# A change to a kernel

A Trainium2 kernel in raw Bass. Each change is traced through the code before it is run; then its result is given, and at the end why.

## The inputs

From the reference program:

~~~python
kernel_name = 'mk_seq_postln_d1_jaxref_r8_047b36'
_drawn_inputs = setup_inputs
def setup_inputs(seed: int=0):
    np.random.seed(seed)
    _w = jnp.asarray
    def _L0_attn_setup():
        import jax, jax.numpy as jnp
        import numpy as np
        B, T, C = (4, 256, 128)
        NH = 16
        HS = C // NH
        key = jax.random.key(seed)
        k1, k2, k3, k4, k5 = jax.random.split(key, 5)
        s_in = 1.0 / np.sqrt(C)
        x = jax.random.normal(k1, (B, T, C), dtype=jnp.float32)
        w_attn = jax.random.normal(k2, (C, 3 * C), dtype=jnp.float32) * s_in
        b_attn = jnp.zeros((3 * C,), dtype=jnp.float32)
        w_proj = jax.random.normal(k3, (C, C), dtype=jnp.float32) * s_in
        b_proj = jnp.zeros((C,), dtype=jnp.float32)
        return {'x': x, 'w_attn': w_attn, 'b_attn': b_attn, 'w_proj': w_proj, 'b_proj': b_proj}
    _L0_attn_in = _L0_attn_setup()
    def _L0_ffn_setup():
        import jax, jax.numpy as jnp
        import numpy as np
        DIM = 128
        def _reference_tuple_inner(x, W_r, W_k, W_v, mu_r, mu_k):
            B, T, C = x.shape
            x_prev = jnp.concatenate([jnp.zeros((B, 1, C), x.dtype), x[:, :-1, :]], axis=1)
            xr = mu_r * x + (1.0 - mu_r) * x_prev
            xk = mu_k * x + (1.0 - mu_k) * x_prev
            r = jax.nn.sigmoid(jnp.einsum('btc,dc->btd', xr, W_r))
            k = jnp.einsum('btc,dc->btd', xk, W_k)
            k_act = jnp.square(jax.nn.relu(k))
            out = r * jnp.einsum('btc,dc->btd', k_act, W_v)
            new_state = x[:, -1, :]
            return (out, new_state)
        key = jax.random.key(seed)
        ks = jax.random.split(key, 6)
        B, T, C = (8, 256, DIM)
        x = jax.random.normal(ks[0], (B, T, C), dtype=jnp.float32)
        s = 1.0 / np.sqrt(C)
        W_r = jax.random.uniform(ks[1], (C, C), jnp.float32, -s, s)
        W_k = jax.random.uniform(ks[2], (C, C), jnp.float32, -s, s)
        W_v = jax.random.uniform(ks[3], (C, C), jnp.float32, -s, s)
        mu_r = jax.random.uniform(ks[4], (C,), jnp.float32)
        mu_k = jax.random.uniform(ks[5], (C,), jnp.float32)
        return {'x': x, 'W_r': W_r, 'W_k': W_k, 'W_v': W_v, 'mu_r': mu_r, 'mu_k': mu_k}
    _L0_ffn_in = _L0_ffn_setup()
    _d = {'L0_attn_x': _L0_attn_in['x'], 'L0_attn_w_attn': _L0_attn_in['w_attn'], 'L0_attn_b_attn': _L0_attn_in['b_attn'], 'L0_attn_w_proj': _L0_attn_in['w_proj'], 'L0_attn_b_proj': _L0_attn_in['b_proj'], 'L0_ffn_W_r': _L0_ffn_in['W_r'], 'L0_ffn_W_k': _L0_ffn_in['W_k'], 'L0_ffn_W_v': _L0_ffn_in['W_v'], 'L0_ffn_mu_r': _L0_ffn_in['mu_r'], 'L0_ffn_mu_k': _L0_ffn_in['mu_k']}
    _x0 = _d['L0_attn_x']
    _d['L0_attn_x'] = jax.random.normal(jax.random.fold_in(jax.random.key(seed), 1), (8, 512, 128), dtype=_x0.dtype)
    del _x0
    return _d
def setup_inputs(seed=0):
    import zlib
    import numpy as np
    out = dict(_drawn_inputs(seed))
    spreads = {'L0_attn_b_attn': (0.0, 0.1), 'L0_attn_b_proj': (0.0, 0.1)}
    factors = {'L0_ffn_W_r': 3.02, 'L0_ffn_mu_r': 6.064}
    for name, (base, spread) in spreads.items():
        noise = np.random.default_rng([zlib.crc32(name.encode()), seed]).standard_normal(out[name].shape)
        drawn = base * np.exp(spread * noise) if base else spread * noise
        out[name] = jnp.asarray(drawn.astype(out[name].dtype))
    for name, factor in factors.items():
        out[name] = (out[name] * factor).astype(out[name].dtype)
    return out
~~~

## The kernel

This version passes the check below. Parts that the changes do not touch are left out, as marked.

~~~python
from contextlib import ExitStack
import concourse.bass as bass
from concourse import mybir
F32 = mybir.dt.float32
BF16 = mybir.dt.bfloat16
U32 = mybir.dt.uint32
ALU = mybir.AluOpType
ACT = mybir.ActivationFunctionType
AX_X = mybir.AxisListType.X
P = 128
NB, T, C = 8, 512, 128
NH = 16
HD = C // NH
NT = T // P
HG = 4
SLOTS = NH // HG
SCALE = float(HD) ** -0.5
EPS = 1e-5
LOWEST = -3.4e38
MASKED = -1e30
Q_PARTS = (0, 0, 0, 1, 1, 2)
K_PARTS = (0, 1, 2, 0, 1, 0)
MAX_ROW = len(Q_PARTS) * HD
PAIRS = SLOTS // 2
VW = 32
PCOL = (0, 512, 1024, 896)
# ... lines 27 to 29 left out
EX_FILLS = [[(2 * p + h, t) for h, t in fill] for p in range(HG // 2) for fill in EX_PAIR]
MX_FILLS = [[(2 * p + h, t) for h, t in fill] for p in range(HG // 2) for fill in MX_PAIR]
EX_UNITS, MX_UNITS = len(EX_FILLS), len(MX_FILLS)
# ... lines 33 to 52 stand in the diff
        n[SHARED_BANK[name]] += 1
        at[-1, name] = n[SHARED_BANK[name]]
    for b in range(NB):
        for name in SHARED_ORDER:
            prev_missing = b == 0 and name in ("Y1", "ynT", "proj", "x1T", "kT", "r", "kv")
# ... lines 58 to 63 left out
        at[NB, name] = n[SHARED_BANK[name]]
    return at
SHARED_USES = shared_uses()
LOOP_FROM, LOOP_TO = 2, 6
# ... lines 68 to 70 left out
    first = SHARED_USES[LOOP_FROM, name]
    per = SHARED_USES[LOOP_FROM + 1, name] - first
    return (b - LOOP_FROM) * per + first
def wait(eng, sem, value):
    if not isinstance(value, int) or value > 0:
        eng.wait_ge(sem, value)
# ... lines 77 to 80 left out
def block_kernel(nc, x, w_attn, b_attn, w_proj, b_proj, W_r, W_k, W_v, mu_r, mu_k, out):
    with ExitStack() as ctx:
        def sb(name, shape, dt=F32):
            return ctx.enter_context(nc.sbuf_tensor(name, shape, dt))
        def sem(name):
            return ctx.enter_context(nc.semaphore(name))
        ident = sb("ident", [P, P])
# ... lines 88 to 91 left out
        zero_b = sb("zero_b", [2 * NH, T], BF16)
# ... lines 93 to 95 left out
        w_o = sb("w_o", [P, C])
        w_ffn = sb("w_ffn", [P, 3, C])
        w_ffnT = sb("w_ffnT", [P, 3, C])
# ... lines 99 to 104 left out
        mu = [sb(f"mu{i}", [P, 1]) for i in range(2)]
        mu_rest = [sb(f"mu_rest{i}", [P, 1]) for i in range(2)]
        exponent = sb("exponent", [P, NT])
        x_in = [sb(f"x_in{i}", [P, NT, C]) for i in range(2)]
        x_res = [sb(f"x_res{i}", [P, NT, C]) for i in range(2)]
        xT = sb("xT", [P, T])
        q_part = sb("q_part", [P, 3, T], BF16)
        k_part = sb("k_part", [P, 3, T], BF16)
        q_rest = sb("q_rest", [P, T])
        k_rest = sb("k_rest", [P, T])
        q_st = [sb(f"q_st{i}", [P, NH, T], BF16) for i in range(2)]
        k_st = [sb(f"k_st{i}", [P, NH, T], BF16) for i in range(2)]
        vals = [sb(f"vals{i}", [P, NT, NH, VW]) for i in range(2)]
        yn = sb("yn", [P, NT, C])
        ynT = sb("ynT", [P, T])
        h1 = sb("h1", [P, NT, C])
        x1 = sb("x1", [P, NT, C])
        mix_cur = [sb(f"mix_cur{i}", [P, T]) for i in range(2)]
        mix_prev = [sb(f"mix_prev{i}", [P, T]) for i in range(2)]
        mixT = [sb(f"mixT{i}", [P, T]) for i in range(2)]
        gate = sb("gate", [P, NT, C])
        relu = sb("relu", [P, T])
        kact = sb("kact", [P, T])
        gated = sb("gated", [P, NT, C])
        h2 = sb("h2", [P, NT, C])
        o_sb = sb("o_sb", [P, NT, C])
        stats = [sb(f"stats{i}", [P, NT, 6]) for i in range(2)]
        mv = [sb(f"mv{i}", [P, NT, 2]) for i in range(2)]
        var_eps = [sb(f"var_eps{i}", [P, NT]) for i in range(2)]
        rstd = [sb(f"rstd{i}", [P, NT]) for i in range(2)]
# ... lines 135 to 140 left out
        rden = sb("rden", [P, NT, HG, 2])
        def bank_of(name):
            return ctx.enter_context(nc.psum_tensor(name, [P, T], F32))
        mx_ps = [bank_of(f"mx_ps{i}") for i in range(MX_BANKS)]
        ex_ps = [bank_of(f"ex_ps{i}") for i in range(EX_BANKS)]
        pv_ps = bank_of("pv_ps")
# ... lines 147 to 153 left out
        consts_v = sem("consts_v")
        ones_stacked = [sem(f"ones_stacked{i}") for i in range(2)]
        q_stacked, k_stacked = sem("q_stacked"), sem("k_stacked")
# ... lines 157 to 161 left out
        pv_done, yT_done, rden_done = sem("pv_done"), sem("yT_done"), sem("rden_done")
# ... lines 163 to 165 left out
        mid = [sem("q_mid"), sem("k_mid")]
        low = [sem("q_low"), sem("k_low")]
        xres_ready = sem("xres_ready")
        bn = [sem("bn1"), sem("bn2")]
        mean_var = [sem("mean_var1"), sem("mean_var2")]
        var_ready = [sem("var_ready1"), sem("var_ready2")]
        rstd_ready = [sem("rstd_ready1"), sem("rstd_ready2")]
        x1_done, o_done, h2_done = sem("x1_done"), sem("o_done"), sem("h2_done")
# ... lines 174 to 179 stand in the diff
        Q_DMAS = 16 * (len(Q_PARTS) + 1)
        K_DMAS = 16 * len(K_PARTS)
        def fixed(b):
            return isinstance(b, int)
        def has_prev(b):
            return not fixed(b) or b >= 1
        def has_next(b):
            return not fixed(b) or b <= NB - 2
        def exists(b, g):
            return not fixed(b) or 0 <= SLOTS * b + g < NB * SLOTS
        def over_sequences(eng, body):
# ... lines 191 to 195 left out
            for b in range(LOOP_TO, NB):
                body(b, b % 2)
        def wait_full(eng, name, b):
            i = SHARED_BANK[name]
            wait(eng, sh_full[i], shared_use(name, b))
# ... lines 201 to 219 stand in the diff
                sp.dma_start(q_st[par][MAX_ROW:MAX_ROW + 2, first::SLOTS, :],
                             m_rows[:, :]).then_inc(rows_stacked, 16)
            def store(b):
                wait(sp, o_done, b * NT + NT)
                sp.dma_start(out_d[b], o_sb[:, :, :]).then_inc(stored, 16)
# ... lines 225 to 230 left out
            for w, wd in enumerate((W_r, W_k, W_v)):
                sp.dma_start(w_ffn[:, w, :], wd).then_inc(w_loaded, 16)
            sp.dma_start(w_o[:, :], w_proj).then_inc(w_loaded, 16)
            sp.dma_start(b_v[:, :], b_attn[2 * C:3 * C].rearrange("(p a) -> p a", a=1)).then_inc(vecs_loaded, 16)
            sp.dma_start(b_o[:, :], b_proj.partition_broadcast(P)).then_inc(vecs_loaded, 16)
            for i, m in enumerate((mu_r, mu_k)):
# ... lines 237 to 250 stand in the diff
                    if g == 0:
                        if not fixed(b) or b >= 2:
                            wait_read(sp, "proj", b - 1)
                        sp.dma_start(x_res[par][:, :, :], x_d[b]).then_inc(xres_loaded[par], 16)
                    if exists(b, g + 1):
# ... lines 256 to 263 left out
                    elif g == 1 and has_next(b):
                        for which in range(2):
                            stack(which, 2, b + 1, 1 - par)
                    if g == 2 and (not fixed(b) or b >= 2):
                        store(b - 2)
                    if g == 3 and (not fixed(b) or b + 2 < NB):
                        wait_read(sp, "xT", b - 1)
# ... lines 271 to 278 stand in the diff
            def bank(name, b):
                i = SHARED_BANK[name]
                wait(pe, sh_read[i], shared_use(name, b) - 1)
                return sh_ps[i], sh_full[i]
            def transpose4(name, b, src):
                ps, full = bank(name, b)
                for t in range(NT):
                    last = pe.transpose(ps[:, t * P:(t + 1) * P], src(t), ident[:, :])
                last.then_inc(full, 1)
            def product4(name, b, lhs, rhs):
                ps, full = bank(name, b)
                for t in range(NT):
                    last = mm(ps[:, t * P:(t + 1) * P], lhs[:, t * P:(t + 1) * P], rhs, start=True, stop=True)
# ... lines 292 to 354 left out
            def attention_transposed(step_b):
                wait_read(pe, "Y1", step_b)
                transpose4("ynT", step_b, lambda t: yn[:, t, :])
            def project(step_b):
                wait_read(pe, "ynT", step_b)
                product4("proj", step_b, ynT, w_o[:, :])
            def x1_transposed(step_b, b):
                wait(pe, x1_done, b * NT + NT)
                transpose4("x1T", step_b, lambda t: x1[:, t, :])
            def ffn_in(step_b, b):
                wait(pe, mixed, b * 2 + 1)
                product("kT", step_b, w_ffnT[:, 1, :], mixT[1][:, :])
            def ffn_gate(step_b, b):
                wait(pe, mixed, b * 2 + 2)
                product4("r", step_b, mixT[0], w_ffnT[:, 0, :])
            def ffn_out(step_b, b):
                wait(pe, kact_done, b + 1)
                product4("kv", step_b, kact, w_ffnT[:, 2, :])
# ... lines 373 to 378 left out
            pe.wait_ge(w_loaded, 64)
            ps, full = bank("wT", -1)
# ... lines 381 to 387 stand in the diff
            pe.wait_ge(ones_stacked[0], 16)
            for u in range(MX_UNITS):
# ... lines 390 to 395 left out
            def body(b, par):
                for g in range(SLOTS):
                    for step in range(STEPS):
# ... lines 399 to 405 left out
                        if step in PV_AT and exists(b, g - 1):
                            if g:
# ... lines 408 to 452 stand in the diff
                ps, read = wait_full(act, name, b)
                act.activation(dst, ps[0:dst.shape[0], 0:cols], ACT.Copy).then_inc(read, 1)
            def exps(b, g, u):
                if u == 0:
                    wait(act, pv_done, b * SLOTS + (g - 1))
                wait(act, ex_full, b * (SLOTS * EX_UNITS) + (g * EX_UNITS + u + 1))
                src = ex_ps[u % EX_BANKS][:, :]
                (h, t), *more = EX_FILLS[u]
                if (h + 1, t) in more:
                    src = src.rearrange("p (h q) -> p h q", h=2)
                    dst = probs[g % 2][:, h:h + 2, PCOL[t]:PCOL[t] + T - t * P]
# ... lines 464 to 469 left out
            def sums(b, j):
                wait(act, pv_done, b * SLOTS + (2 * j + 2))
                if j == 1:
                    wait_full(act, "Y0", b)
                elif has_prev(b):
                    wait_full(act, "Y1", b)
                act.activation(yT[:, :], pv_ps[:, :], ACT.Copy).then_inc(yT_done, 1)
            q_and_k = (("q", q_part, q_rest, b_q), ("k", k_part, k_rest, b_k))
            def highs(i, step_b, b):
                name, part, _, bias = q_and_k[i]
                wait(act, (q_stacked, k_stacked)[i], b * (Q_DMAS, K_DMAS)[i])
                ps, _ = wait_full(act, name, step_b)
                act.activation(part[:, 0, :], ps[:, :], ACT.Identity, bias=bias[:, 0:1]).then_inc(high[i], 1)
            def mids(i, step_b, b):
                name, part, rest, _ = q_and_k[i]
                wait_read(act, name, step_b)
                act.activation(part[:, 1, :], rest[:, :], ACT.Copy).then_inc(mid[i], 1)
# ... lines 487 to 503 left out
            def rectify(step_b):
                ps, read = wait_full(act, "kT", step_b)
                act.activation(relu[:, :], ps[:, :], ACT.Relu).then_inc(read, 1)
            def gates(step_b):
                ps, read = wait_full(act, "r", step_b)
                act.activation(gate[:, :, :], ps[:, :].rearrange("p (t c) -> p t c", t=NT), ACT.Tanh, scale=0.5
                               ).then_inc(read, 1)
# ... lines 511 to 514 left out
            mids(0, -1, 0)
            mids(1, -1, 0)
            act.wait_ge(consts_g, 12)
            values(-1, 0, 0)
# ... lines 519 to 562 stand in the diff
                filled = b * (SLOTS * MX_UNITS) + (g * MX_UNITS + u + 1)
# ... lines 564 to 572 left out
                src = mx_ps[u % MX_BANKS][:, 0:n * heads].rearrange("p (h k) -> p h k", h=heads)
# ... lines 574 to 582 left out
            def rests(i, step_b, b):
                name, part, rest, bias = (("q", q_part, q_rest, b_q), ("k", k_part, k_rest, b_k))[i]
                wait(dve, high[i], b + 1)
                wait(dve, low[i], b)
                ps, read = wait_full(dve, name, step_b)
                dve.scalar_tensor_tensor(out=rest[:, :], in0=ps[:, :], scalar=bias[:, 0:1], in1=part[:, 0, :],
                                         op0=ALU.add, op1=ALU.subtract).then_inc(read, 1)
            def normalise(name, step_b, b, j):
# ... lines 591 to 593 left out
                dve.reciprocal(r, y[:, :, 2 * HD:2 * HD + 2]).then_inc(rden_done, 1)
                wait(dve, rden_done, b * PAIRS + (j + 1))
                if j == 0 and has_prev(b):
                    wait_full(dve, "ynT", step_b)
# ... lines 598 to 613 stand in the diff
                wait(dve, xres_ready, b + 1)
                wait(dve, x1_done, b * NT)
# ... lines 616 to 648 stand in the diff
                dve.tensor_scalar(mu_rest[i][:, :], mu[i][:, :], -1.0, 1.0, ALU.mult, ALU.add).then_inc(consts_v, 1)
            dve.wait_ge(b_qk_loaded, 32)
            rests(0, -1, 0)
            rests(1, -1, 0)
            dve.memset(q_st[1][:, :, :].bitcast(U32), 0).then_inc(consts_v, 1)
# ... lines 654 to 660 left out
            def body(b, par):
                for g in range(SLOTS):
                    for step in range(STEPS):
                        if exists(b, g + 2):
                            if g < 2:
# ... lines 666 to 690 stand in the diff
                        else:
# ... lines 692 to 705 stand in the diff
                wait_apart(pool, exp_done, b * (SLOTS * EX_UNITS) + (g * EX_UNITS + 5 * pair + 5), passed_g)
                for t in range(NT):
# ... lines 708 to 717 stand in the diff
                                   b_out[:, :].unsqueeze(1).to_broadcast([P, NT, C]), ALU.add).then_inc(xres_ready, 1)
            def deviations(i, b):
                wait(pool, mean_var[i], b * NT + NT)
                wait_apart(pool, (x1_done, o_done)[i], b * NT, passed_g)
# ... lines 722 to 734 stand in the diff
                    pool.memset(dst[:, :, s, 2 * HD + s:2 * HD + s + 1], 1.0).then_inc(consts_g, 1)
            def squares(step_b):
                wait_read(pool, "kT", step_b)
                pool.tensor_tensor(kact[:, :], relu[:, :], relu[:, :], ALU.mult).then_inc(kact_done, 1)
# ... lines 739 to 755 left out
            pool.affine_select(out=mask_wide[:, T - P:T], in_=mask_wide[:, T - P:T], compare_op=ALU.is_ge,
                               fill=MASKED, base=0, pattern=[[-1, P]], channel_multiplier=1).then_inc(mask_ready, 1)
# ... lines 758 to 764 stand in the diff
            ones_column(1)
            pool.memset(exponent[:, :], -0.5).then_inc(consts_g, 1)
            for i in range(2):
# ... lines 768 to 795 stand in the diff
    import numpy as _np
# ... lines 797 to 810 left out
~~~

## The check

Each version is built for the chip and then run in the instruction-level simulator with its race detector on. The run must end, and the outputs must be finite and agree with the reference within bounds. A version can fail by a data race, a semaphore race, a deadlock, NaN or inf, wrong values, a read of memory that it has not written, or a refusal by the build. The simulator fills memory that was never written with NaN and refuses most reads of bytes that still belong to an earlier tile.

## Change 1, to the kernel above

~~~diff
--- before.py
+++ after.py
@@ -33,20 +33,25 @@
 STEPS = MX_UNITS
 EX_AT = {p * len(MX_PAIR) + i: p * len(EX_PAIR) + i for p in range(HG // 2) for i in range(len(EX_PAIR))}
 PV_AT = {2: 0, 4: 1, 6: 2, 8: 3}
+PE_AT = {"maxT0": 2, "maxT1": 15, "maxT2": 26, "maxT3": 39, "xT": 3, "q": 7, "k": 9, "v": 22, "Y0": 35,
+         "Y1": 12, "ynT": 16, "proj": 20, "x1T": 30, "kT": 38, "r": 41, "kv": 44}
+ACT_AT = {"maxT0": 3, "maxT1": 16, "maxT2": 27, "maxT3": 40, "xT": 5, "q": 8, "k": 12, "q_mid": 13, "k_mid": 15,
+          "v": 23, "sums0": 33, "sums1": 10, "ynT": 18, "share0": 31, "share1": 32, "share2": 34, "share3": 36,
+          "kT": 39, "r": 42}
+DVE_AT = {"Y0": 37, "Y1": 14, "q": 10, "k": 13, "add1": 21, "stats1": 22, "stats1b": 23, "aggregates1": 24,
+          "norm1": 27, "norm1b": 28, "gated": 45, "add2": 45, "stats2": 46, "stats2b": 47, "aggregates2": 0,
+          "norm2": 3, "norm2b": 4}
+POOL_AT = {"deviations2": 0, "residual": 0, "q_low": 3, "k_low": 3, "deviations1": 6, "mix1": 7, "mix0": 9,
+           "squares": 9}
 MX_BANKS = 3
 EX_BANKS = 2
 def head_of(g, h):
     return h * SLOTS + g
-SHARED_ORDER = (
-    "maxT0 xT q k Y1 "
-    "ynT maxT1 proj "
-    "x1T maxT2 v Y0 kT "
-    "r maxT3 kv"
-).split()
+SHARED_ORDER = sorted(PE_AT, key=PE_AT.get)
 HEAD_ORDER = "xT q k v wT bp maxT3".split()
-TAIL_ORDER = "Y1 ynT proj x1T kT r kv".split()
-SHARED_BANK = dict.fromkeys("maxT0 q Y1 maxT1 x1T Y0 r kv wT".split(), 0) | \
-    dict.fromkeys("xT k ynT proj maxT2 v kT maxT3 bp".split(), 1)
+TAIL_ORDER = ["Y1"]
+SHARED_BANK = dict.fromkeys("maxT0 q Y1 maxT1 proj maxT2 Y0 maxT3 kv wT".split(), 0) | \
+    dict.fromkeys("xT k ynT v x1T kT r bp".split(), 1)
 def shared_uses():
     n, at = [0, 0], {}
     for name in HEAD_ORDER:
@@ -174,6 +179,12 @@
         key_shares, mixed = sem("key_shares"), sem("mixed")
         kact_done = sem("kact_done")
         stored = sem("stored")
+        yn_half, ynT_half, proj_half = sem("yn_half"), sem("ynT_half"), sem("proj_half")
+        ynT_copied, h1_half, x1T_half = sem("ynT_copied"), sem("h1_half"), sem("x1T_half")
+        prev_half, mixed_half, kT_half = sem("prev_half"), sem("mixed_half"), sem("kT_half")
+        relu_half = sem("relu_half")
+        kact_half, r_half, gate_half = sem("kact_half"), sem("r_half"), sem("gate_half")
+        kv_half, gated_half, h2_half = sem("kv_half"), sem("gated_half"), sem("h2_half")
         passed_v, passed_g, passed_s = sem("passed_v"), sem("passed_g"), sem("passed_s")
         x_d = x.rearrange("b (t p) c -> b p t c", p=P)
         out_d = out.rearrange("b (t p) c -> b p t c", p=P)
@@ -201,19 +212,26 @@
             return sh_ps[i], sh_read[i]
         def wait_read(eng, name, b):
             wait(eng, sh_read[SHARED_BANK[name]], shared_use(name, b))
+        ynT_ps = x1T_ps = kv_ps = [mx_ps[0], ex_ps[0]]
+        proj_ps = kT_ps = [mx_ps[1], ex_ps[1]]
+        r_ps = [mx_ps[2], pv_ps]
+        HALF = T // 2
+        half_tiles = lambda half: range(half * NT // 2, (half + 1) * NT // 2)
+        half_cols = lambda half: slice(half * HALF, (half + 1) * HALF)
+        in_bank = lambda t: slice(t * P % HALF, t * P % HALF + P)
         block = ctx.enter_context(nc.Block())
         @block.sync
         def _(sp):
             def stack(which, part, b, par):
                 if part == 0:
                     wait_apart(sp, exp_done, (b - 1) * (SLOTS * EX_UNITS), passed_s)
+                if which == 0 and part == 0:
+                    sp.dma_start(q_st[par][MAX_ROW:MAX_ROW + 2, :, :], zero_b[:, :]).then_inc(q_stacked, 16)
                 st, part_of, sem_of = ((q_st[par], q_part, q_stacked), (k_st[par], k_part, k_stacked))[which]
                 wait(sp, (high, mid, low)[part][which], b + 1)
                 for band, band_part in enumerate((Q_PARTS, K_PARTS)[which]):
                     if band_part == part:
                         sp.dma_start(st[band * HD:(band + 1) * HD, :, :], part_of[:, part, :]).then_inc(sem_of, 16)
-                if which == 0 and part == 0:
-                    sp.dma_start(st[MAX_ROW:MAX_ROW + 2, :, :], zero_b[:, :]).then_inc(q_stacked, 16)
             def stack_maxima(b, par, g, step_b, name):
                 wait_read(sp, name, step_b)
                 first = head_of(g, 0)
@@ -237,14 +255,14 @@
                 sp.dma_start(mu[i][:, :], m.rearrange("(p a) -> p a", a=1)).then_inc(vecs_loaded, 16)
             sp.wait_ge(consts_g, 5)
             sp.dma_start(k_st[0][MAX_ROW:MAX_ROW + 2, :, :], neg_one[:, :]).then_inc(ones_stacked[0], 16)
-            sp.wait_ge(consts_v, 1)
+            sp.wait_ge(consts_v, 4)
             for part in range(3):
                 for which in range(2):
                     stack(which, part, 0, 0)
             sp.dma_start(x_in[1][:, :, :], x_d[1]).then_inc(xin_loaded[1], 16)
             sp.wait_ge(consts_g, 13)
             sp.dma_start(k_st[1][MAX_ROW:MAX_ROW + 2, :, :], neg_one[:, :]).then_inc(ones_stacked[1], 16)
-            sp.wait_ge(consts_v, 7)
+            sp.wait_ge(consts_v, 8)
             stack_maxima(0, 0, 0, -1, "maxT3")
             def body(b, par):
                 for g in range(SLOTS):
@@ -271,8 +289,12 @@
                         sp.dma_start(x_in[par][:, :, :], x_d[b + 2]).then_inc(xin_loaded[par], 16)
             over_sequences(sp, body)
             store(NB - 2)
-            store(NB - 1)
-            sp.wait_ge(stored, 16 * NB)
+            for half in range(2):
+                tiles = half_tiles(half)
+                sp.wait_ge(o_done, (NB - 1) * NT + tiles.stop)
+                sp.dma_start(out_d[NB - 1][:, tiles.start:tiles.stop, :], o_sb[:, tiles.start:tiles.stop, :]
+                             ).then_inc(stored, 16)
+            sp.wait_ge(stored, 16 * (NB + 1))
         @block.tensor
         def _(pe):
             mm = pe.matmul
@@ -381,7 +403,7 @@
             for w in range(3):
                 last = pe.transpose(ps[:, w * P:(w + 1) * P], w_ffn[:, w, :], ident[:, :])
             last.then_inc(full, 1)
-            pe.wait_ge(consts_v, 4)
+            pe.wait_ge(consts_v, 5)
             ps, full = bank("bp", -1)
             mm(ps[:, 0:C], b_v_wide[:, :], w_o[:, :], start=True, stop=True).then_inc(full, 1)
             pe.wait_ge(consts_g, 9)
@@ -408,45 +430,69 @@
                                 weighted_values(b, par, g - 1, PV_AT[step])
                             else:
                                 weighted_values(b - 1, 1 - par, SLOTS - 1, PV_AT[step])
-                        if step == 3 and exists(b, g + 1):
+                        at = g * STEPS + step
+                        if at == PE_AT[f"maxT{g}"] and exists(b, g + 1):
                             max_transposed(f"maxT{g}", b, b, g + 1)
-                        if (g, step) == (2, 10):
+                        if at == PE_AT["Y0"]:
                             back_to_rows("Y0", b, b, 0)
                         if has_next(b):
-                            if (g, step) == (0, 4):
+                            if at == PE_AT["xT"]:
                                 x_transposed(b, b + 1, 1 - par)
-                            elif (g, step) == (0, 6):
+                            if at == PE_AT["q"]:
                                 queries(b)
-                            elif (g, step) == (0, 8):
+                            if at == PE_AT["k"]:
                                 keys(b)
-                            elif (g, step) == (2, 7):
+                            if at == PE_AT["v"]:
                                 values(b)
                         if has_prev(b):
-                            if (g, step) == (0, 10):
+                            if at == PE_AT["Y1"]:
                                 back_to_rows("Y1", b, b - 1, 1)
-                            elif (g, step) == (1, 1):
+                            if at == PE_AT["ynT"]:
                                 attention_transposed(b)
-                            elif (g, step) == (1, 4):
+                            if at == PE_AT["proj"]:
                                 project(b)
-                            elif (g, step) == (2, 2):
+                            if at == PE_AT["x1T"]:
                                 x1_transposed(b, b - 1)
-                            elif (g, step) == (2, 11):
+                            if at == PE_AT["kT"]:
                                 ffn_in(b, b - 1)
-                            elif (g, step) == (3, 1):
+                            if at == PE_AT["r"]:
                                 ffn_gate(b, b - 1)
-                            elif (g, step) == (3, 5):
+                            if at == PE_AT["kv"]:
                                 ffn_out(b, b - 1)
             over_sequences(pe, body)
             last_b = NB - 1
             for t in range(NT):
                 weighted_values(last_b, last_b % 2, SLOTS - 1, t)
             back_to_rows("Y1", NB, last_b, 1)
-            attention_transposed(NB)
-            project(NB)
-            x1_transposed(NB, last_b)
-            ffn_in(NB, last_b)
-            ffn_gate(NB, last_b)
-            ffn_out(NB, last_b)
+            for half in range(2):
+                pe.wait_ge(yn_half, half + 1)
+                for t in half_tiles(half):
+                    last = pe.transpose(ynT_ps[half][:, in_bank(t)], yn[:, t, :], ident[:, :])
+                last.then_inc(ynT_half, 1)
+            for half in range(2):
+                pe.wait_ge(ynT_copied, half + 1)
+                for t in half_tiles(half):
+                    last = mm(proj_ps[half][:, in_bank(t)], ynT[:, t * P:(t + 1) * P], w_o[:, :], start=True, stop=True)
+                last.then_inc(proj_half, 1)
+            for half in range(2):
+                pe.wait_ge(x1_done, last_b * NT + half_tiles(half).stop)
+                for t in half_tiles(half):
+                    last = pe.transpose(x1T_ps[half][:, in_bank(t)], x1[:, t, :], ident[:, :])
+                last.then_inc(x1T_half, 1)
+            for half in range(2):
+                cols = half_cols(half)
+                pe.wait_ge(mixed_half, 2 * half + 1)
+                mm(kT_ps[half][:, 0:HALF], w_ffnT[:, 1, :], mixT[1][:, cols], start=True, stop=True).then_inc(kT_half, 1)
+                pe.wait_ge(mixed_half, 2 * half + 2)
+                for t in half_tiles(half):
+                    last = mm(r_ps[half][:, in_bank(t)], mixT[0][:, t * P:(t + 1) * P], w_ffnT[:, 0, :],
+                              start=True, stop=True)
+                last.then_inc(r_half, 1)
+                pe.wait_ge(kact_half, half + 1)
+                for t in half_tiles(half):
+                    last = mm(kv_ps[half][:, in_bank(t)], kact[:, t * P:(t + 1) * P], w_ffnT[:, 2, :],
+                              start=True, stop=True)
+                last.then_inc(kv_half, 1)
         @block.scalar
         def _(act):
             def copy(name, b, dst, cols=T):
@@ -519,44 +565,60 @@
             copy("wT", -1, w_ffnT[:, :, :].rearrange("p w c -> p (w c)"), 3 * C)
             max_rows("maxT3", -1, 0)
             act.wait_ge(consts_g, 16)
-            act.wait_ge(consts_v, 6)
+            act.wait_ge(consts_v, 7)
             def body(b, par):
                 for g in range(SLOTS):
                     for step in range(STEPS):
                         if step in EX_AT:
                             exps(b, g, EX_AT[step])
-                        if step == 4 and exists(b, g + 1):
+                        at = g * STEPS + step
+                        if at == ACT_AT[f"maxT{g}"] and exists(b, g + 1):
                             max_rows(f"maxT{g}", b, b * SLOTS + (g + 1))
-                        if (g, step) == (2, 9):
+                        if at == ACT_AT["sums0"]:
                             sums(b, 0)
+                        if at == ACT_AT["sums1"] and has_prev(b):
+                            sums(b - 1, 1)
                         if has_next(b):
-                            if (g, step) == (0, 5):
+                            if at == ACT_AT["xT"]:
                                 copy("xT", b, xT[:, :])
-                            elif (g, step) in ((0, 7), (0, 9)):
-                                highs((step - 7) // 2, b, b + 1)
-                            elif (g, step) in ((0, 10), (1, 1)):
-                                mids(g, b, b + 1)
-                            elif (g, step) == (2, 8):
+                            for i, name in enumerate(("q", "k")):
+                                if at == ACT_AT[name]:
+                                    highs(i, b, b + 1)
+                                if at == ACT_AT[f"{name}_mid"]:
+                                    mids(i, b, b + 1)
+                            if at == ACT_AT["v"]:
                                 values(b, b + 1, 1 - par)
                         if has_prev(b):
-                            if (g, step) == (0, 9):
-                                sums(b - 1, 1)
-                            elif (g, step) == (1, 2):
+                            if at == ACT_AT["ynT"]:
                                 copy("ynT", b, ynT[:, :])
-                            elif g == 2 and step in (3, 5, 6, 7):
-                                share((3, 5, 6, 7).index(step), b, b - 1)
-                            elif (g, step) == (3, 0):
+                            for i in range(4):
+                                if at == ACT_AT[f"share{i}"]:
+                                    share(i, b, b - 1)
+                            if at == ACT_AT["kT"]:
                                 rectify(b)
-                            elif (g, step) == (3, 2):
+                            if at == ACT_AT["r"]:
                                 gates(b)
             over_sequences(act, body)
             last_b = NB - 1
             sums(last_b, 1)
-            copy("ynT", NB, ynT[:, :])
-            for i in range(4):
-                share(i, NB, last_b)
-            rectify(NB)
-            gates(NB)
+            for half in range(2):
+                cols = half_cols(half)
+                act.wait_ge(ynT_half, half + 1)
+                act.activation(ynT[:, cols], ynT_ps[half][:, 0:HALF], ACT.Copy).then_inc(ynT_copied, 1)
+            for half in range(2):
+                first, n = (1, HALF) if half == 0 else (HALF + 1, HALF - 1)
+                act.wait_ge(x1T_half, half + 1)
+                for i in (1, 0):
+                    act.activation(mix_prev[i][:, first:first + n], x1T_ps[half][:, 0:n], ACT.Copy,
+                                   scale=mu_rest[i][:, 0:1]).then_inc(prev_half, 1)
+            for half in range(2):
+                tiles, cols = half_tiles(half), half_cols(half)
+                act.wait_ge(kT_half, half + 1)
+                act.activation(relu[:, cols], kT_ps[half][:, 0:HALF], ACT.Relu).then_inc(relu_half, 1)
+                act.wait_ge(r_half, half + 1)
+                act.activation(gate[:, tiles.start:tiles.stop, :],
+                               r_ps[half][:, 0:HALF].rearrange("p (t c) -> p t c", c=C), ACT.Tanh, scale=0.5
+                               ).then_inc(gate_half, 1)
         @block.vector
         def _(dve):
             def reduce_maxima(b, g, u):
@@ -598,16 +660,17 @@
                 dst = yn[:, :, :].rearrange("p t (h g d) -> p (t h) g d", h=HG, d=HD)[:, :, 2 * j:2 * j + 2, :]
                 dve.tensor_tensor(dst, y[:, :, 0:2 * HD].rearrange("p i (s d) -> p i s d", s=2),
                                   r.unsqueeze(3).to_broadcast([P, NT * HG, 2, HD]), ALU.mult).then_inc(read, 1)
-            def statistics(i, b, src):
+            def statistics(i, b, src, tiles):
+                for t in tiles:
+                    dve.bn_stats(stats[i][:, t, :], src[:, t, :]).then_inc(bn[i], 1)
+            def aggregates(i, b):
                 wait(dve, rstd_ready[i], b)
-                for t in range(NT):
-                    dve.bn_stats(stats[i][:, t, :], src[:, t, :]).then_inc(bn[i], 1)
                 wait_apart(dve, bn[i], b * NT + NT, passed_v)
                 for t in range(NT):
                     dve.bn_aggr(mv[i][:, t, :], stats[i][:, t, :]).then_inc(mean_var[i], 1)
-            def normed(i, b, src, dst, done):
+            def normed(i, b, src, dst, done, tiles):
                 wait(dve, rstd_ready[i], b + 1)
-                for t in range(NT):
+                for t in tiles:
                     dve.tensor_scalar(dst[:, t, :], src[:, t, :], mv[i][:, t, 0:1], rstd[i][:, t:t + 1],
                                       ALU.subtract, ALU.mult).then_inc(done, 1)
             def attention_added(step_b, b, par):
@@ -616,33 +679,39 @@
                 ps, read = wait_full(dve, "proj", step_b)
                 dve.tensor_tensor(h1[:, :, :], ps[:, :].rearrange("p (t c) -> p t c", t=NT), x_res[par][:, :, :],
                                   ALU.add).then_inc(read, 1)
-            def attention_statistics(step_b, b):
+            def attention_statistics(step_b, b, tiles=range(NT)):
                 wait_read(dve, "proj", step_b)
-                statistics(0, b, h1)
-            def attention_normed(step_b, b):
+                statistics(0, b, h1, tiles)
+            def attention_aggregates(b):
+                aggregates(0, b)
+            def attention_normed(step_b, b, tiles=range(NT)):
                 wait(dve, h2_done, b)
-                normed(0, b, h1, x1, x1_done)
-            def ffn_added(step_b, b):
+                normed(0, b, h1, x1, x1_done, tiles)
+            def ffn_gated(step_b, b):
                 wait(dve, o_done, b * NT)
                 ps, read = wait_full(dve, "kv", step_b)
                 wait_read(dve, "r", step_b)
                 dve.scalar_tensor_tensor(out=gated[:, :, :], in0=gate[:, :, :], scalar=1.0,
                                          in1=ps[:, :].rearrange("p (t c) -> p t c", t=NT),
                                          op0=ALU.add, op1=ALU.mult).then_inc(read, 1)
+            def ffn_added(step_b, b):
                 wait_read(dve, "kv", step_b)
                 dve.scalar_tensor_tensor(out=h2[:, :, :], in0=gated[:, :, :], scalar=0.5, in1=x1[:, :, :],
                                          op0=ALU.mult, op1=ALU.add).then_inc(h2_done, 1)
-            def ffn_statistics(b):
+            def ffn_statistics(b, tiles=range(NT)):
                 wait(dve, h2_done, b + 1)
-                statistics(1, b, h2)
-            def ffn_normed(b):
+                statistics(1, b, h2, tiles)
+            def ffn_aggregates(b):
+                aggregates(1, b)
+            def ffn_normed(b, tiles=range(NT)):
                 wait(dve, stored, b * 16)
-                normed(1, b, h2, o_sb, o_done)
-            dve.memset(q_st[0][:, :, :].bitcast(U32), 0).then_inc(consts_v, 1)
+                normed(1, b, h2, o_sb, o_done, tiles)
+            dve.memset(q_st[0][:, 0:NH // 2, :].bitcast(U32), 0).then_inc(consts_v, 1)
             dve.wait_ge(w_in_loaded, 16)
             for i, w in enumerate((w_q, w_k)):
                 dve.tensor_copy(w[:, :].rearrange("p (d h) -> p d h", d=HD),
                                 w_in[:, i * C:(i + 1) * C].rearrange("p (h d) -> p d h", d=HD)).then_inc(consts_v, 1)
+            dve.memset(q_st[0][:, NH // 2:NH, :].bitcast(U32), 0).then_inc(consts_v, 1)
             dve.wait_ge(vecs_loaded, 64)
             dve.tensor_copy(b_v_wide[:, :], b_v[:, 0:1].to_broadcast([P, P])).then_inc(consts_v, 1)
             for i in range(2):
@@ -666,25 +735,43 @@
                                 reduce_maxima(b, g + 2, step)
                             else:
                                 reduce_maxima(b + 1, g - 2, step)
-                        if (g, step) == (2, 11):
+                        at = g * STEPS + step
+                        if at == DVE_AT["Y0"]:
                             normalise("Y0", b, b, 0)
-                        if has_next(b) and (g, step) in ((0, 8), (0, 10)):
-                            rests((step - 8) // 2, b, b + 1)
-                        if (g, step) == (0, 3) and (not fixed(b) or b >= 2):
-                            ffn_normed(b - 2)
+                        if has_next(b):
+                            for i, name in enumerate(("q", "k")):
+                                if at == DVE_AT[name]:
+                                    rests(i, b, b + 1)
+                        if not fixed(b) or b >= 2:
+                            if at == DVE_AT["aggregates2"]:
+                                ffn_aggregates(b - 2)
+                            if at == DVE_AT["norm2"]:
+                                ffn_normed(b - 2, (0, 1))
+                            if at == DVE_AT["norm2b"]:
+                                ffn_normed(b - 2, (2, 3))
                         if has_prev(b):
-                            if (g, step) == (0, 11):
+                            if at == DVE_AT["Y1"]:
                                 normalise("Y1", b, b - 1, 1)
-                            elif (g, step) == (1, 5):
+                            if at == DVE_AT["add1"]:
                                 attention_added(b, b - 1, 1 - par)
-                            elif (g, step) == (1, 6):
-                                attention_statistics(b, b - 1)
-                            elif (g, step) == (2, 0):
-                                attention_normed(b, b - 1)
-                            elif (g, step) == (3, 6):
+                            if at == DVE_AT["stats1"]:
+                                attention_statistics(b, b - 1, (0, 1))
+                            if at == DVE_AT["stats1b"]:
+                                attention_statistics(b, b - 1, (2, 3))
+                            if at == DVE_AT["aggregates1"]:
+                                attention_aggregates(b - 1)
+                            if at == DVE_AT["norm1"]:
+                                attention_normed(b, b - 1, (0, 1))
+                            if at == DVE_AT["norm1b"]:
+                                attention_normed(b, b - 1, (2, 3))
+                            if at == DVE_AT["gated"]:
+                                ffn_gated(b, b - 1)
+                            if at == DVE_AT["add2"]:
                                 ffn_added(b, b - 1)
-                            elif (g, step) == (3, 8):
-                                ffn_statistics(b - 1)
+                            if at == DVE_AT["stats2"]:
+                                ffn_statistics(b - 1, (0, 1))
+                            if at == DVE_AT["stats2b"]:
+                                ffn_statistics(b - 1, (2, 3))
                     if exists(b, g + 2):
                         if g < 2:
                             max_parts(b, g + 2, f"maxT{g}", b)
@@ -692,14 +779,68 @@
                             max_parts(b + 1, g - 2, f"maxT{g}", b)
             over_sequences(dve, body)
             last_b = NB - 1
+            ffn_aggregates(last_b - 1)
             ffn_normed(last_b - 1)
-            normalise("Y1", NB, last_b, 1)
-            attention_added(NB, last_b, last_b % 2)
-            attention_statistics(NB, last_b)
-            attention_normed(NB, last_b)
-            ffn_added(NB, last_b)
-            ffn_statistics(last_b)
-            ffn_normed(last_b)
+            y_ps, _ = wait_full(dve, "Y1", NB)
+            y = y_ps[:, :].rearrange("p (t h w) -> p (t h) w", t=NT, h=HG)
+            rec = rden[:, :, :, :].rearrange("p t h s -> p (t h) s")
+            dve.reciprocal(rec, y[:, :, 2 * HD:2 * HD + 2]).then_inc(rden_done, 1)
+            dve.wait_ge(rden_done, NB * PAIRS)
+            for half in range(2):
+                part = slice(half * NT * HG // 2, (half + 1) * NT * HG // 2)
+                dst = yn[:, :, :].rearrange("p t (h g d) -> p (t h) g d", h=HG, d=HD)[:, part, SLOTS - 2:SLOTS, :]
+                dve.tensor_tensor(dst, y[:, part, 0:2 * HD].rearrange("p i (s d) -> p i s d", s=2),
+                                  rec[:, part, :].unsqueeze(3).to_broadcast([P, NT * HG // 2, 2, HD]), ALU.mult
+                                  ).then_inc(yn_half, 1)
+            def sum_statistics(i, half, total, total_done):
+                tiles = half_tiles(half)
+                dve.wait_ge(total_done, half + 1)
+                for t in tiles:
+                    dve.bn_stats(stats[i][:, t, :], total[:, t, :]).then_inc(bn[i], 1)
+                dve.wait_ge(bn[i], last_b * NT + tiles.stop)
+                for t in tiles:
+                    dve.bn_aggr(mv[i][:, t, :], stats[i][:, t, :]).then_inc(mean_var[i], 1)
+            def half_normed(i, half, total, dst, done):
+                dve.wait_ge(rstd_ready[i], last_b + half + 1)
+                for t in half_tiles(half):
+                    dve.tensor_scalar(dst[:, t, :], total[:, t, :], mv[i][:, t, 0:1], rstd[i][:, t:t + 1],
+                                      ALU.subtract, ALU.mult).then_inc(done, 1)
+            dve.wait_ge(xres_ready, NB)
+            for half in range(2):
+                tiles = half_tiles(half)
+                dve.wait_ge(proj_half, half + 1)
+                dve.tensor_tensor(h1[:, tiles.start:tiles.stop, :],
+                                  proj_ps[half][:, 0:HALF].rearrange("p (t c) -> p t c", c=C),
+                                  x_res[last_b % 2][:, tiles.start:tiles.stop, :], ALU.add).then_inc(h1_half, 1)
+                sum_statistics(0, half, h1, h1_half)
+            for half in range(2):
+                half_normed(0, half, h1, x1, x1_done)
+            for half in range(2):
+                for n, i in enumerate((1, 0)):
+                    dve.wait_ge(prev_half, 2 * half + n + 1)
+                    cols = half_cols(half)
+                    dve.scalar_tensor_tensor(out=mixT[i][:, cols], in0=x1T_ps[half][:, 0:HALF], scalar=mu[i][:, 0:1],
+                                             in1=mix_prev[i][:, cols], op0=ALU.mult, op1=ALU.add
+                                             ).then_inc(mixed_half, 1)
+            for half in range(2):
+                cols = half_cols(half)
+                dve.wait_ge(relu_half, half + 1)
+                dve.tensor_tensor(kact[:, cols], relu[:, cols], relu[:, cols], ALU.mult).then_inc(kact_half, 1)
+            for half in range(2):
+                tiles = half_tiles(half)
+                here = slice(tiles.start, tiles.stop)
+                dve.wait_ge(kv_half, half + 1)
+                dve.wait_ge(gate_half, half + 1)
+                dve.scalar_tensor_tensor(out=gated[:, here, :], in0=gate[:, here, :], scalar=1.0,
+                                         in1=kv_ps[half][:, 0:HALF].rearrange("p (t c) -> p t c", c=C),
+                                         op0=ALU.add, op1=ALU.mult).then_inc(gated_half, 1)
+                dve.wait_ge(gated_half, half + 1)
+                dve.scalar_tensor_tensor(out=h2[:, here, :], in0=gated[:, here, :], scalar=0.5, in1=x1[:, here, :],
+                                         op0=ALU.mult, op1=ALU.add).then_inc(h2_half, 1)
+                sum_statistics(1, half, h2, h2_half)
+            dve.wait_ge(stored, 16 * last_b)
+            for half in range(2):
+                half_normed(1, half, h2, o_sb, o_done)
         @block.gpsimd
         def _(pool):
             def zero_behind(b, g, pair):
@@ -708,10 +849,10 @@
                     blocks = probs[g % 2][:, 2 * pair:2 * pair + 2, PCOL[t]:PCOL[t] + P]
                     pool.affine_select(out=blocks, in_=blocks, compare_op=ALU.is_ge, fill=0.0, base=0,
                                        pattern=[[0, 2], [1, P]], channel_multiplier=-1).then_inc(causal, 1)
-            def lows(b):
-                for i, (part, rest) in enumerate(((q_part, q_rest), (k_part, k_rest))):
-                    wait(pool, mid[i], b + 1)
-                    pool.tensor_tensor(part[:, 2, :], rest[:, :], part[:, 1, :], ALU.subtract).then_inc(low[i], 1)
+            def lows(i, b):
+                part, rest = ((q_part, q_rest), (k_part, k_rest))[i]
+                wait(pool, mid[i], b + 1)
+                pool.tensor_tensor(part[:, 2, :], rest[:, :], part[:, 1, :], ALU.subtract).then_inc(low[i], 1)
             def residual_biased(b, par):
                 wait(pool, xres_loaded[par], (b // 2 + 1) * 16 if fixed(b) else (b - par) * 8 + 16)
                 pool.tensor_tensor(x_res[par][:, :, :], x_res[par][:, :, :],
@@ -722,13 +863,14 @@
                 pool.tensor_scalar(var_eps[i][:, :], mv[i][:, :, 1], EPS, None, ALU.add).then_inc(var_ready[i], 1)
                 wait(pool, var_ready[i], b + 1)
                 pool.tensor_tensor(rstd[i][:, :], var_eps[i][:, :], exponent[:, :], ALU.pow).then_inc(rstd_ready[i], 1)
-            def mix(step_b, b):
+            def mix(i, step_b, b):
+                if i == 1:
+                    wait(pool, key_shares, b + 1)
+                else:
+                    wait_read(pool, "x1T", step_b)
                 if has_prev(b):
-                    wait_full(pool, "r", step_b - 1)
-                wait(pool, key_shares, b + 1)
-                pool.tensor_tensor(mixT[1][:, :], mix_cur[1][:, :], mix_prev[1][:, :], ALU.add).then_inc(mixed, 1)
-                wait_read(pool, "x1T", step_b)
-                pool.tensor_tensor(mixT[0][:, :], mix_cur[0][:, :], mix_prev[0][:, :], ALU.add).then_inc(mixed, 1)
+                    wait_full(pool, ("r", "kT")[i], step_b - 1)
+                pool.tensor_tensor(mixT[i][:, :], mix_cur[i][:, :], mix_prev[i][:, :], ALU.add).then_inc(mixed, 1)
             def ones_column(par):
                 dst = vals[par][:, :, :, :].rearrange("p t (i s) w -> p (t i) s w", s=2)
                 for s in range(2):
@@ -758,7 +900,8 @@
             pool.memset(vals[0][:, :, :, :], 0.0).then_inc(consts_g, 1)
             pool.wait_ge(consts_g, 10)
             ones_column(0)
-            lows(0)
+            lows(0, 0)
+            lows(1, 0)
             pool.memset(k_st[1][:, :, :].bitcast(U32), 0).then_inc(consts_g, 1)
             pool.memset(vals[1][:, :, :, :], 0.0).then_inc(consts_g, 1)
             pool.wait_ge(consts_g, 14)
@@ -768,28 +911,45 @@
                 pool.memset(mix_prev[i][:, 0:1], 0.0).then_inc(consts_g, 1)
             pool.wait_ge(consts_g, 19)
             wait_read(pool, "bp", -1)
+            def others(b, par, at):
+                if at == POOL_AT["deviations2"] and (not fixed(b) or b >= 2):
+                    deviations(1, b - 2)
+                if at == POOL_AT["residual"]:
+                    residual_biased(b, par)
+                if has_next(b):
+                    if at == POOL_AT["q_low"]:
+                        lows(0, b + 1)
+                    if at == POOL_AT["k_low"]:
+                        lows(1, b + 1)
+                if has_prev(b):
+                    if at == POOL_AT["deviations1"]:
+                        deviations(0, b - 1)
+                    if at == POOL_AT["mix1"]:
+                        mix(1, b, b - 1)
+                    if at == POOL_AT["mix0"]:
+                        mix(0, b, b - 1)
+                    if at == POOL_AT["squares"]:
+                        squares(b)
             def body(b, par):
                 for g in range(SLOTS):
-                    if g == 0:
-                        residual_biased(b, par)
-                    elif g == 1 and has_next(b):
-                        lows(b + 1)
-                    elif (g, has_prev(b)) == (3, True):
-                        squares(b)
+                    others(b, par, 3 * g)
                     zero_behind(b, g, 0)
-                    if (g, has_prev(b)) == (1, True):
-                        deviations(0, b - 1)
-                    elif (g, has_prev(b)) == (2, True):
-                        mix(b, b - 1)
-                    elif (g, has_prev(b)) == (3, True):
-                        deviations(1, b - 1)
+                    others(b, par, 3 * g + 1)
                     zero_behind(b, g, 1)
+                    others(b, par, 3 * g + 2)
             over_sequences(pool, body)
             last_b = NB - 1
-            deviations(0, last_b)
-            mix(NB, last_b)
-            squares(NB)
-            deviations(1, last_b)
+            deviations(1, last_b - 1)
+            for i in range(2):
+                for half in range(2):
+                    tiles = half_tiles(half)
+                    here = slice(tiles.start, tiles.stop)
+                    pool.wait_ge(mean_var[i], last_b * NT + tiles.stop)
+                    pool.tensor_scalar(var_eps[i][:, here], mv[i][:, here, 1], EPS, None, ALU.add
+                                       ).then_inc(var_ready[i], 1)
+                    pool.wait_ge(var_ready[i], last_b + half + 1)
+                    pool.tensor_tensor(rstd[i][:, here], var_eps[i][:, here], exponent[:, here], ALU.pow
+                                       ).then_inc(rstd_ready[i], 1)
 _INS = ["L0_attn_x", "L0_attn_w_attn", "L0_attn_b_attn", "L0_attn_w_proj", "L0_attn_b_proj",
         "L0_ffn_W_r", "L0_ffn_W_k", "L0_ffn_W_v", "L0_ffn_mu_r", "L0_ffn_mu_k"]
 def kernel(**inputs):
~~~

### Trace

1. The diff, in order.
   - Step tables `PE_AT`, `ACT_AT`, `DVE_AT` and `POOL_AT` are added. `SHARED_ORDER` is sorted from `PE_AT`. `SHARED_BANK` is redrawn, with maxT3 and proj now on bank 0 and x1T and r on bank 1. `TAIL_ORDER` is only Y1.
   - Fifteen half semaphores, `ynT_copied` and aliases of `mx_ps`, `ex_ps` and `pv_ps` are added for the tail.
   - In sync, the `zero_b` DMA moves ahead of the `high` wait, the consts_v counts become 4 and 8, and the last store is split.
   - In tensor, consts_v becomes 5, dispatch goes by table and the tail runs in halves. Scalar changes the same way, with consts_v 7.
   - In vector, statistics split from aggregates, normed splits by tiles, gated splits from added, the q_st[0] memset is in two parts and the tail is in halves.
   - In gpsimd, `lows` and `mix` split, `others` dispatches, and the tail is in halves.

2. Constants. consts_v on VectorE: first half memset 1, two weight copies 3, second half memset 4, b_v_wide 5, two mu_rest 7, q_st[1] memset 8. Sync waits 4 before stacking into q_st[0] and 8 before the maxima. Tensor waits 5 before `b_v_wide`, scalar 7. All agree.

3. Shared order. Sorted: maxT0 2, xT 3, q 7, k 9, Y1 12, maxT1 15, ynT 16, proj 20, v 22, maxT2 26, x1T 30, Y0 35, kT 38, maxT3 39, r 41, kv 44. There are no ties. The old step numbers reach 11, as in (2,11), and the tables reach 47, which agrees with 12 steps for each of four g. Each maxT lies in its own g: 2, 15, 26, 39.

4. Could a bank be asked for before its reader can run? Bank 0: maxT0 2, ACT 3; q 7, DVE 10; Y1 12, DVE 14; maxT1 15, ACT 16; proj 20, DVE 21; maxT2 26, ACT 27; Y0 35, DVE 37; maxT3 39, ACT 40; kv 44, DVE 45. Bank 1: xT 3, ACT 5; k 9, ACT 12 then DVE 13; ynT 16, ACT 18; v 22, ACT 23; x1T 30, ACT 31 to 36; kT 38, ACT 39; r 41, ACT 42. Every reader stands at a step before the next use of its bank, so the chains only run forward.

5. Could GpSimd's in-order queue block PV? `deviations1` at 6 opens g=2 and needs the aggregates at DVE 24; norm1 at 27 follows. `mix1` at 7 stands after `zero_behind(2,0)` and needs ACT 31 and 32. Slot 9 runs mix0, then squares, needing ACT 36 and 39. PV of g=2 at steps 38 to 44 needs only the masks of g=2, all issued before slot 9. Masks of g=3 are needed in the next sequence. There is no cycle.

6. `mix` waits for `("r", "kT")[i]` of the previous step, the matmul that reads `mixT[i]`. For b=2 the linear formula extrapolates to step 1, a full step, so the value holds. `mixed` is still raised by i=1 first, matching `b * 2 + 1`.

7. The moved `zero_b` DMA. Can it overwrite rows in use? The wait on exp_done for all of b-1 comes first, and PE's reads for those exps are finished. Can its +16 stand in for an older increment? PE issued block b's maxima after q_stacked, ahead of the last exps of b-1, so older counts are full.

8. `statistics` loses its rstd_ready wait. For b-1, stats[1] is rewritten at step 46; the previous aggregates were at step 0 and norm2 at step 3 waited rstd_ready, which follows those aggregates. `aggregates` keeps the wait before it rewrites mv. `ffn_gated` waits o_done before h2 changes. The tail takes aggregates and norm of sequence 6, sequence 5 having been done in b=7.

9. Tail counters. bn and mean_var reach 30 then 32; rstd_ready is 7 before, then 8 and 9, against waits `last_b + half + 1`, 8 and 9. rden_done reaches 16 = NB * PAIRS. x1_done and o_done reach 30 and 32. stored: seven stores plus two halves, 9 * 16 = 144, which is waited for; VectorE waits 112 before rewriting o_sb.

10. Tail waits that vanished: h2, mv[1] and x1 are rewritten without an o_done or h2_done wait. Their last VectorE readers precede the reciprocal, whose completion VectorE itself awaits by rden_done. The Trainium skill calls the VectorE queue strict FIFO in its PSUM page; sequence 6's normed reads are also several waited instructions old. PE's x1 reads of step 7 precede Y1 on its queue. No unordered pair appears.

11. Tail banks. ynT and x1T use mx0/ex0: ynT_copied is awaited. proj and kT use mx1/ex1: x1_done follows the proj reads. kv reuses mx0/ex0 after kact_half, which follows all mixing. r uses mx2 and pv_ps, both long read. First use of mx0 follows yn_half and the last reductions; ex0 follows the last exps through sums and Y1.

12. Indices. mix_prev half 0 writes columns 1 to 256, half 1 writes 257 to 511, column 0 keeps its zero. mixT half 1 needs column 256, written by half 0. `in_bank` gives 0:128 and 128:256. yn parts are 8 of 16 rows of (t h), g 2:4. Each VectorE op takes one PSUM input.

13. One place remains: scalar copies x1T_ps[half] for i=1, then i=0, while VectorE, released by prev_half 1, reads the same bank for i=1. Nothing orders the VectorE read against the second ScalarE read. Both are reads, so no bytes can be wrong through ordering. The Trainium skill, under PSUM, says ScalarE-read with VectorE-read on one bank and quadrant collides on silicon. Whether the simulator's detector counts two reads is not settled by any printed line.

14. Weighing. Counters, banks, halves and masks agree, and no missing producer or cycle was found. The riskiest access is the paired read of x1T_ps in the tail. Its data is closed by x1T_half, its exclusivity is not closed. As an ordinary race needs a write, the forecast leans to a pass, with a bank conflict as the likeliest failure.

Verdict before the run: it passes the check (chance of passing: 66 in 100).

### Result

The version failed with a data race.

~~~text
PsumBankConflict: PSUM bank conflict (core 0): DVE READ(mx_ps0) and the earlier Activation READ(mx_ps0) both use PSUM bank 0, partitions 0-31, and nothing orders them: the earlier instruction is Activation instruction #478 and engine DVE is only synchronized with Activation instructions through #477.
Prior Instruction I-4623 : ACT Activation out=[dt.float32@mix_prev0_set+1:[[512, 128], [1, 256]]] in=[dt.float32@mx_ps0_set:[[512, 128], [1, 256]], 0, dt.float32@mu_rest0_set:[[1, 128], [1, 1]], 0] func=ActivationFunctionType.Copy  update:S[prev_half]++1
Current Instruction I-6102 : DVE TensorScalarPtr wait:S[prev_half]>=1 out=[dt.float32@mixT1_set:[[512, 128], [1, 256]]] in=[dt.float32@mx_ps0_set:[[512, 128], [1, 256]], dt.float32@mu1_set:[[1, 128], [1, 1]], dt.float32@mix_prev1_set:[[512, 128], [1, 256]]] op0=AluOpType.mult reverse0=False op1=AluOpType.add reverse1=False apply_transpose=False is_tensor_scalar_addr=False is_scalar_tensor_tensor=True is_tensor_tensor_scan=False negate_second_output=False  update:S[mixed_half]++1
~~~

## Trying a fix

Step 13 found this fault: `prev_half` >= 1 releases DVE I-6102 onto `mx_ps0`, while Activation instruction #478, the i=0 copy, may still read it; #477 is the copy waited for. Each half needs both copies finished before VectorE reads its bank; `ex_ps[0]` repeats the slip.

~~~diff
--- before.py
+++ after.py
@@ -817,6 +817,6 @@
                 half_normed(0, half, h1, x1, x1_done)
             for half in range(2):
-                for n, i in enumerate((1, 0)):
-                    dve.wait_ge(prev_half, 2 * half + n + 1)
+                dve.wait_ge(prev_half, 2 * half + 2)
+                for i in (1, 0):
                     cols = half_cols(half)
                     dve.scalar_tensor_tensor(out=mixT[i][:, cols], in0=x1T_ps[half][:, 0:HALF], scalar=mu[i][:, 0:1],
~~~

The waits become 2 and 4, exactly the counts after ScalarE's two copies of each half, so its reads of `mx_ps[0]` and `ex_ps[0]` precede VectorE's. ScalarE's copies depend only on `x1T_half`, so no cycle arises. Mixing still runs i=1 then i=0, keeping the `mixed_half` counts. The remaining tail handovers recount cleanly; the main risk is a later conflict that the stopped run had not reached. Chance of passing: 88 in 100.

The patched version passed the check.

The pass confirms that waits of 2 and 4 remove the reported conflict and that no later one stops the run; the patched version was not run on a chip. The patch cures the fault. It gives up only the overlap of VectorE's i=1 mix with ScalarE's i=0 copy of the same half, which was the collision itself. VectorE may still mix half 0 while ScalarE copies half 1 from the other bank.

## Why change 1 failed

The deciding rule is in the message and in the Trainium skill's PSUM page: two engines may not access one bank and quadrant at once, reads against reads included. Before the change, the sums were made by GpSimd's `mix` from `mix_cur` and `mix_prev` in SBUF, so VectorE did not read x1T's bank there. A chip would be harmed when the two reads overlap: the page measured `PSUM_COLLISION` and mostly wrong data for the colliding readers. Whether they overlap in this kernel was not run.

The trace in hindsight. Steps 13 and 14 went wrong. Step 13 found the exact pair and wrote "Nothing orders the VectorE read against the second ScalarE read", then set it aside with "Both are reads, so no bytes can be wrong through ordering". The PSUM page says the opposite: colliding readers mostly get wrong data. Step 14 then took "an ordinary race needs a write" as its ground for a pass, although the page that step 13 had just cited counts two such reads as a collision. The wait `2 * half + n + 1` with n 0, against two increments per half, showed it before the run.

Step 11 tested each bank only between one use and the next, and did not test sharing between two reading engines within one use.

To carry over. When a change lets a second engine start on a PSUM bank after the first of several reads by another engine, count the increments and see that the second engine is ordered against every one of those reads that shares a quadrant with its own access; two reads of one bank and quadrant collide too when they overlap in time.
